# Reordering of the per-row PE work items, double-buffered context transposes, and the routing-rank matmuls moved into spare columns of the attention-output PSUM bank

A Trainium2 kernel in raw Bass, reviewed for correctness before it was run.

## The reference

~~~python
import numpy as np
import jax
import jax.numpy as jnp
def _softmax(x, axis=-1):
    return jax.nn.softmax(x, axis=axis)
def _gelu(x):
    return jax.nn.gelu(x, approximate=True)
def _silu(x):
    return jax.nn.silu(x)
def _sigmoid(x):
    return jax.nn.sigmoid(x)
def _layernorm(x, axis=-1, eps=1e-05):
    m = jnp.mean(x, axis=axis, keepdims=True)
    v = jnp.var(x, axis=axis, keepdims=True)
    return (x - m) / jnp.sqrt(v + eps)
def _scatter_add(tgt, idx, src, axis=0):
    return tgt.at[idx].add(src)
def _segment_sum(src, seg, n):
    return jax.ops.segment_sum(src, seg, n)
kernel_name = 'mk_xattn_ffn_d1_seqx_r4_7d5f06'
def setup_inputs(seed: int=0):
    np.random.seed(seed)
    _w = jnp.asarray
    def _rec_inputs():
        import jax
        import jax.numpy as jnp
        _rk = jax.random.key(seed)
        x = -0.0002928 + 1 * jax.random.normal(jax.random.fold_in(_rk, 1), (32, 256, 256), jnp.float32)
        _lenS = 256 - jax.random.randint(jax.random.fold_in(_rk, 7), (32,), 0, max(1, 256 // 4) + 1, jnp.int32)
        _lenS2 = 256 - jax.random.randint(jax.random.fold_in(_rk, 8), (32,), 0, max(1, 256 // 4) + 1, jnp.int32)
        _ctx_1024P = jax.random.normal(jax.random.fold_in(_rk, 11), (32, 16, 256), jnp.float32)
        _ctx_1024c = jax.random.dirichlet(jax.random.fold_in(_rk, 511), 0.3 * jnp.ones((16,), jnp.float32), (32, 256))
        _ctx_1024t = jnp.einsum('bsk,bkd->bsd', _ctx_1024c, _ctx_1024P)
        _ctx_1024t = _ctx_1024t * jax.lax.rsqrt(jnp.mean(jnp.square(_ctx_1024t)) + 1e-12) * 0.953939
        ctx_1024 = -1.39393e-06 + 0.999914 * (_ctx_1024t + 0.3 * jax.random.normal(jax.random.fold_in(_rk, 611), (32, 256, 256), jnp.float32))
        _validS = jnp.arange(256)[None, :] < _lenS[:, None]
        _validS2 = jnp.arange(256)[None, :] < _lenS2[:, None]
        _causal = jnp.tril(jnp.ones((256, 256), dtype=bool))
        mask_BxS2_bf0 = jnp.logical_not(jnp.ones((32, 256), dtype=bool))
        return (x, ctx_1024, mask_BxS2_bf0)
    x, ctx_1024, mask_BxS2_bf0 = _rec_inputs()
    def _L0_xattn_setup():
        import jax, jax.numpy as jnp
        import numpy as np
        DIM = 256
        HEADS = 16
        DIM_HEAD = 64
        INNER = HEADS * DIM_HEAD
        B, N = (2, 512)
        SCALE = DIM_HEAD ** (-0.5)
        key = jax.random.key(seed)
        ks = jax.random.split(key, 9)
        s_in = 1.0 / np.sqrt(DIM)
        s_inner = 1.0 / np.sqrt(INNER)
        return {'q': jax.random.normal(ks[0], (B, N, DIM), jnp.float32), 'k': jax.random.normal(ks[1], (B, N, DIM), jnp.float32), 'v': jax.random.normal(ks[2], (B, N, DIM), jnp.float32), 'Wq': jax.random.normal(ks[3], (DIM, INNER), jnp.float32) * s_in, 'Wk': jax.random.normal(ks[4], (DIM, INNER), jnp.float32) * s_in, 'Wv': jax.random.normal(ks[5], (DIM, INNER), jnp.float32) * s_in, 'Wo': jax.random.normal(ks[6], (INNER, DIM), jnp.float32) * s_inner, 'bo': jax.random.normal(ks[7], (DIM,), jnp.float32) * s_inner, 'mask': jnp.zeros((B, N), dtype=bool)}
    _L0_xattn_all = _L0_xattn_setup()
    _L0_xattn_in = {k: v for k, v in _L0_xattn_all.items() if k in ('Wq', 'Wk', 'Wv', 'Wo', 'bo')}
    del _L0_xattn_all
    def _L0_ffn_setup():
        import jax, jax.numpy as jnp
        import numpy as np
        B, K, D = (128, 32, 256)
        E = 32
        H = int(D * 0.25)
        def _rsqrt_uniform(key, shape, d):
            bound = d ** (-0.5)
            return jax.random.uniform(key, shape, jnp.float32, -bound, bound)
        key = jax.random.key(seed)
        ks = jax.random.split(key, 7)
        return {'x': jax.random.normal(ks[0], (B, K, D), jnp.float32), 'router_w': _rsqrt_uniform(ks[1], (E, D), D), 'router_b': _rsqrt_uniform(ks[2], (E,), D), 'weights1': _rsqrt_uniform(ks[3], (E, D, H), H), 'bias1': _rsqrt_uniform(ks[4], (E, H), H), 'weights2': _rsqrt_uniform(ks[5], (E, H, D), D), 'bias2': _rsqrt_uniform(ks[6], (E, D), D)}
    _L0_ffn_all = _L0_ffn_setup()
    _L0_ffn_in = {k: v for k, v in _L0_ffn_all.items() if k in ('router_w', 'router_b', 'weights1', 'bias1', 'weights2', 'bias2')}
    del _L0_ffn_all
    return {'x': x, 'ctx_1024': ctx_1024, 'mask_BxS2_bf0': mask_BxS2_bf0, 'L0_xattn_Wq': _L0_xattn_in['Wq'], 'L0_xattn_Wk': _L0_xattn_in['Wk'], 'L0_xattn_Wv': _L0_xattn_in['Wv'], 'L0_xattn_Wo': _L0_xattn_in['Wo'], 'L0_xattn_bo': _L0_xattn_in['bo'], 'L0_ffn_router_w': _L0_ffn_in['router_w'], 'L0_ffn_router_b': _L0_ffn_in['router_b'], 'L0_ffn_weights1': _L0_ffn_in['weights1'], 'L0_ffn_bias1': _L0_ffn_in['bias1'], 'L0_ffn_weights2': _L0_ffn_in['weights2'], 'L0_ffn_bias2': _L0_ffn_in['bias2']}
def reference(x, ctx_1024, mask_BxS2_bf0, L0_xattn_Wq, L0_xattn_Wk, L0_xattn_Wv, L0_xattn_Wo, L0_xattn_bo, L0_ffn_router_w, L0_ffn_router_b, L0_ffn_weights1, L0_ffn_bias1, L0_ffn_weights2, L0_ffn_bias2):
    import jax
    import jax.numpy as jnp
    def _L0_xattn_ref(q, k, v, Wq, Wk, Wv, Wo, bo, mask):
        import jax, jax.numpy as jnp
        import numpy as np
        DIM = 256
        HEADS = 16
        DIM_HEAD = 64
        INNER = HEADS * DIM_HEAD
        B, N = (2, 512)
        SCALE = DIM_HEAD ** (-0.5)
        b, n, _ = q.shape
        h, d = (HEADS, DIM_HEAD)
        def split_heads(x):
            return x.reshape(b, n, h, d).transpose(0, 2, 1, 3)
        qh = split_heads(q @ Wq)
        kh = split_heads(k @ Wk)
        vh = split_heads(v @ Wv)
        dots = jnp.einsum('bhid,bhjd->bhij', qh, kh) * SCALE
        mask_value = -jnp.finfo(dots.dtype).max
        dots = jnp.where(mask[:, None, None, :], mask_value, dots)
        causal = jnp.triu(jnp.ones((n, n), dtype=bool), k=1)
        dots = jnp.where(causal[None, None, :, :], mask_value, dots)
        attn = jax.nn.softmax(dots, axis=-1)
        out = jnp.einsum('bhij,bhjd->bhid', attn, vh)
        out = out.transpose(0, 2, 1, 3).reshape(b, n, h * d)
        return out @ Wo + bo
    def _L0_ffn_ref(x, router_w, router_b, weights1, bias1, weights2, bias2):
        import jax, jax.numpy as jnp
        import numpy as np
        B, K, D = (128, 32, 256)
        E = 32
        H = int(D * 0.25)
        def _rsqrt_uniform(key, shape, d):
            bound = d ** (-0.5)
            return jax.random.uniform(key, shape, jnp.float32, -bound, bound)
        b, k, d = x.shape
        x_flat = x.reshape(-1, d)
        n = x_flat.shape[0]
        logits = x_flat @ router_w.T + router_b
        routed_idx = jnp.argmax(logits, axis=-1)
        def expert_mlp(w1, b1, w2, b2):
            h = jax.nn.relu(x_flat @ w1 + b1)
            return jax.nn.relu(h @ w2 + b2)
        y_all = jax.vmap(expert_mlp)(weights1, bias1, weights2, bias2)
        out_flat = y_all[routed_idx, jnp.arange(n)]
        return out_flat.reshape(b, k, d)
    x = x + _L0_xattn_ref(_layernorm(x, axis=-1), ctx_1024, ctx_1024, L0_xattn_Wq, L0_xattn_Wk, L0_xattn_Wv, L0_xattn_Wo, L0_xattn_bo, mask_BxS2_bf0)
    x = x + _L0_ffn_ref(_layernorm(x, axis=-1), L0_ffn_router_w, L0_ffn_router_b, L0_ffn_weights1, L0_ffn_bias1, L0_ffn_weights2, L0_ffn_bias2)
    return x
_drawn_inputs = setup_inputs
def setup_inputs(seed=0):
    import zlib
    import numpy as np
    out = dict(_drawn_inputs(seed))
    spreads = {}
    factors = {'L0_ffn_bias1': 6.571}
    for name, (base, spread) in spreads.items():
        noise = np.random.default_rng([zlib.crc32(name.encode()), seed]).standard_normal(out[name].shape)
        drawn = base * np.exp(spread * noise) if base else spread * noise
        out[name] = jnp.asarray(drawn.astype(out[name].dtype))
    for name, factor in factors.items():
        out[name] = (out[name] * factor).astype(out[name].dtype)
    return out
~~~

## The kernel before

This version passed the check below.

Parts that the change does not touch are left out, as marked.

~~~python
import numpy as np
import concourse.bass as bass
import concourse.mybir as mybir
F32 = mybir.dt.float32
F32R = mybir.dt.float32r
BF16 = mybir.dt.bfloat16
I32 = mybir.dt.int32
U32 = mybir.dt.uint32
U8 = mybir.dt.uint8
ALU = mybir.AluOpType
ACT = mybir.ActivationFunctionType
AX = mybir.AxisListType
B, N, D, H, DH = 32, 256, 256, 16, 64
INNER = H * DH
E, FH = 32, 64
PAIRS = H // 2
STEPS = B * PAIRS
TOK = B * N
PAGES = (TOK - (E - 1) + 127) // 128 + (E - 1)
ROW = 260
C_MEAN, C_RSTD, C_ID, C_EXP = 256, 257, 258, 259
GRP = 5
NRT, NFW, NFX, NFO = 4, 12, 4, 8
NFH = 3
NGRP = PAGES // GRP
WCOL = 128 + 256 + 1
FLT_MAX = float(np.finfo(np.float32).max)
EPS = 1e-5
ITEMS = [("v", 2), ("v", 3), ("x2T", 0), ("xT", 0), ("cT", 0), ("lg", 0), ("v", 0), ("v", 1)]
AHEAD = 3
SLOTS = 4
NXR = 3
FIRST, LAST = -12, STEPS + 18
def items_of(i):
    row, k = i // PAIRS, i % PAIRS
    out = []
    if k == 7:
        out.append(("rk", row - 2, 0))
    if 0 <= i + AHEAD < STEPS:
        out.append(("qk", (i + AHEAD) // PAIRS, (i + AHEAD) % PAIRS))
    kind, idx = ITEMS[k]
    out.append((kind, row - 2 if kind in ("x2T", "lg") else row if kind == "v" and idx >= 2 else row + 1, idx))
    return [it for it in out if 0 <= it[1] < B]
def attention_ffn_kernel(nc, x, ctx, mask, wq, wk, wv, wo, bo, rwt, rb, fw, out):
    from contextlib import ExitStack
    x_v = x.rearrange("b (t p) d -> b p t d", p=128)
    c_v = ctx.rearrange("b (t p) d -> b p t d", p=128)
    out_v = out.rearrange("b n d -> (b n) d")
    order = [it for i in range(FIRST, LAST) for it in items_of(i)]
    seq = {it: n for n, it in enumerate(order)}
    with ExitStack() as c:
        def sb(name, shape, dt=F32):
            return c.enter_context(nc.sbuf_tensor(name, shape, dt))
        def sem(name):
            return c.enter_context(nc.semaphore(name))
        pages = nc.dram_tensor("pages", [PAGES * 128, ROW], F32, kind="Internal").ap()
        pages_g = pages.rearrange("(g p) c -> p g c", p=128)
        W = {n: (sb(n + "h", [128, 2, INNER], F32R), sb(n + "l", [128, 2, INNER], F32R)) for n in ("q", "k", "v")}
        WO = (sb("woh", [128, PAIRS, D], F32R), sb("wol", [128, PAIRS, D], F32R))
        RWT = sb("rwt", [128, 2, E])
        RB = sb("rb", [128, 2, E])
        BO = sb("bo", [128, 2, D])
        ident = sb("ident", [128, 128])
        tri = sb("tri", [128, 128], BF16)
        ones = sb("ones", [128, 128], BF16)
        iota = sb("iota", [128, E])
        iota_i = sb("iotai", [128, E], I32)
        mhalf = sb("mhalf", [128, 2])
        onesf = sb("onesf", [128, E])
        pre = sb("pre", [128, ROW])
        X = sb("x", [128, 2, 2, D])
        CT = sb("ct", [128, 2, 2, D])
        XBO = sb("xbo", [128, 2, 2, D])
        XH = sb("xh", [128, 2, D])
        XT = (sb("xth", [128, 2, 2, N], F32R), sb("xtl", [128, 2, 2, N], F32R))
        CTT = (sb("ctth", [128, 2, N], F32R), sb("cttl", [128, 2, N], F32R))
        QK = sb("qk", [128, SLOTS, 4, N], F32R)
        QK2 = sb("qk2", [128, SLOTS, 2, 2, N], F32R)
        V = sb("v", [128, 2, 2, INNER])
        PBT = sb("pbt", [128, 2, 2, 2, 386])
        PB, PT = PBT[:, 0, :, :, :], PBT[:, 1, :, :, :]
        OT = (sb("oth", [128, 2, N], F32R), sb("otl", [128, 2, N], F32R))
        MK = sb("mk", [128, 2, N], U8)
        MF = sb("mf", [128, N])
        MN = sb("mn", [128, N])
        M = sb("m", [128, 2, 384])
        DG = sb("dg", [128, 2, 128])
# ... lines 88 to 92 left out
        XR = sb("xr", [128, NXR, 2, ROW])
        XX = sb("xx", [128, 2, 2, D])
        XH2, X2T = XX[:, 0, :, :], XX[:, 1, :, :]
        LG = sb("lg", [128, 2, E])
# ... lines 97 to 99 left out
        OH = sb("oh", [128, 2, E], BF16)
        RK = sb("rk", [128, 2, E])
# ... lines 102 to 118 left out
        RT = [a.rearrange("p (g c) -> p g c", g=GRP) for a in parts(v_flat, GRP * ROW, 3) + parts(pbt_flat, GRP * ROW, 1)]
        FW = parts(pbt_flat, WCOL, 4, GRP * ROW) + parts(ct_flat, WCOL, 2) + parts(xbo_flat, WCOL, 2) + parts(xr_flat, WCOL, 4)
        FX = parts(xx_flat, D, 4)
        FXT, FHT = parts(x_flat, D, 2), parts(x_flat, 128, NFH, 2 * D)
        FO = [MF[:, :], MN[:, :], DG[:, :, :].rearrange("p j n -> p (j n)")] + parts(M[:, :, :].rearrange("p j n -> p (j n)"), D, 3) + parts(XH[:, :, :].rearrange("p t d -> p (t d)"), D, 2)
        PIECES = [("q", 0), ("k", 0), ("v", 0), ("q", 1), ("k", 1), ("v", 1), ("o", 0)]
        STG = [v_flat[:, 0:1024], v_flat[:, 1024:2048], pbt_flat[:, 0:1024], pbt_flat[:, 1024:2048], pbt_flat[:, 2048:3072],
               xx_flat[:, :], v_flat[:, 2048:4096]]
        def piece(k, part):
            n, half = PIECES[k]
            if n == "o":
                return STG[k].rearrange("p (c n) -> p c n", c=PAIRS), WO[part][:, :, :]
            return STG[k].rearrange("p (c n) -> p c n", c=2), W[n][part][:, :, half * 512:half * 512 + 512]
        PS = c.enter_context(nc.psum_tensor("ps", [128, 8, 512], F32))
        B_S, B_PT, B_O, B_WO, B_IT = 0, 2, 4, 5, 6
        l_w = [sem(f"l_w{k}") for k in range(len(PIECES))]
        l_qk = [sem(f"l_qk{j}") for j in range(SLOTS)]
        l_c = [sem(f"l_c{j}") for j in range(5)]
        l_x, l_ct, l_mk = ([sem(f"{n}{j}") for j in range(2)] for n in ("l_x", "l_ct", "l_mk"))
        l_pre = [sem(f"l_pre{j}") for j in range(NGRP)]
        p_s, p_it, p_pt, p_pv, p_wo = (sem(n) for n in ("p_s", "p_it", "p_pt", "p_pv", "p_wo"))
        a_w, a_ex, a_pt, a_oh, a_xt, a_ct, a_qk, a_v, a_x2t = (
            sem(n) for n in ("a_w", "a_ex", "a_pt", "a_oh", "a_xt", "a_ct", "a_qk", "a_v", "a_x2t"))
        (v_c, v_w, v_mx, v_rc, v_pn, v_ol, v_xt, v_ct, v_st, v_xh, v_dg, v_x2, v_s2, v_xh2, v_lg, v_oh, v_cn, v_sc, v_ad, v_t, v_ql, v_fx) = (
            sem(n) for n in ("v_c", "v_w", "v_mx", "v_rc", "v_pn", "v_ol", "v_xt", "v_ct", "v_st", "v_xh", "v_dg", "v_x2", "v_s2", "v_xh2",
                             "v_lg", "v_oh", "v_cn", "v_sc", "v_ad", "v_t", "v_ql", "v_fx"))
        g_c, g_rs, g_xb, g_m, g_r2, g_id, g_nd, g_a, g_t = (
            sem(n) for n in ("g_c", "g_rs", "g_xb", "g_m", "g_r2", "g_id", "g_nd", "g_a", "g_t"))
        g_sc = [[sem(f"g_sc{j}{t}") for t in range(2)] for j in range(NXR)]
        f_rt = [sem(f"f_rt{j}") for j in range(NRT)]
        f_w = [sem(f"f_w{j}") for j in range(NFW)]
        f_o = [sem(f"f_o{j}") for j in range(NFO)]
        fv_x, fp_t, fa_t, fp_h, fa_h, fp_y, fv_o, fv_1 = (
            sem(n) for n in ("fv_x", "fp_t", "fa_t", "fp_h", "fa_h", "fp_y", "fv_o", "fv_1"))
        def waiter(eng):
            seen = {}
            def need(s, n):
                if n > seen.get(s.name, 0):
                    seen[s.name] = n
                    eng.wait_ge(s, n)
            return need
        def evacuated(n):
            if n < 0:
                return []
            kind, b, idx = order[n]
            return {"xT": [(a_xt, b + 1), (v_xt, b + 1)], "cT": [(a_ct, b + 1), (v_ct, b + 1)],
                    "qk": [(a_qk, PAIRS * b + idx + 1), (v_ql, PAIRS * b + idx + 1)], "v": [(a_v, 4 * b + idx + 1)],
                    "x2T": [(a_x2t, b + 1)], "lg": [(v_lg, b + 1)], "rk": [(v_cn, 2 * b + 2)]}[kind]
        def bank_of(it):
            return B_IT + seq[it] % 2
        def jobs(i, k):
            b, r = divmod(i - k, PAIRS)
            return b if r == 0 and 0 <= b < B else None
        SPLITS = {-5: (0, 1), -3: (2,), -2: (3, 4), -1: (5, 6)}
        K_ST1, K_RS1, K_XH = -10, -9, -8
        K_LOAD, K_M, K_DG, K_XB = -13, -6, -4, -3
        K_X2, K_XH2, K_LG, K_PG, K_SCAN, K_ADDR = 11, 17, 21, 23, 24, 25
        block = c.enter_context(nc.Block())
        @block.sync
        def _(sp):
            need = waiter(sp)
            def load(b):
                j = b % 2
                if b >= 2:
                    need(v_xh, 2 * (b - 1))
                    need(g_xb, b - 1)
                sp.dma_start(X[:, j, :, :], x_v[b]).then_inc(l_x[j], 16)
                if b >= 2:
                    need(p_it, seq[("cT", b - 2, 0)] + 1)
                sp.dma_start(CT[:, j, :, :], c_v[b]).then_inc(l_ct[j], 16)
                if b >= 2:
                    need(g_m, 4 * (b - 1))
                sp.dma_start(MK[:, j, :], mask[b].partition_broadcast(128)).then_inc(l_mk[j], 16)
            def spread(i):
                j = i % SLOTS
                need(v_ql, i + 1)
                need(p_s, 2 * (i - SLOTS + 1))
                for h in range(2):
                    own, other = slice(64 * h, 64 * h + 64), slice(64 - 64 * h, 128 - 64 * h)
                    sp.dma_start(QK2[own, j, h, :, :].bitcast(F32), QK[own, j, 0:2, :].bitcast(F32)).then_inc(l_qk[j], 16)
                    sp.dma_start(QK2[other, j, h, :, :].bitcast(F32), QK[own, j, 0:4:3, :].bitcast(F32)).then_inc(l_qk[j], 16)
            def weights(k):
                n, half = PIECES[k]
                src = {"q": wq, "k": wk, "v": wv, "o": wo}[n].rearrange("(c p) n -> p c n", p=128)
                sp.dma_start(piece(k, 0)[0], src if n == "o" else src[:, :, half * 512:half * 512 + 512]).then_inc(l_w[k], 16)
            load(0)
            for k in range(len(PIECES)):
# ... lines 206 to 247 left out
        def _(pe):
            need = waiter(pe)
            need(g_c, 12)
            def product(dst, stat, mov, first, last):
                (sh, sl), (mh, ml) = stat, mov
                pe.matmul(dst, sh, mh, start=first, stop=False)
                pe.matmul(dst, sh, ml, start=False, stop=False)
                return pe.matmul(dst, sl, mh, start=False, stop=last)
            def item(it):
# ... lines 257 to 260 left out
                for s, v in evacuated(n - 2):
                    need(s, v)
                if kind in ("xT", "cT"):
                    if kind == "xT":
                        need(v_xh, 2 * (b + 1))
                        src = XH[:, :, :]
                    else:
                        need(l_ct[j], 16 * (b // 2 + 1))
                        src = CT[:, j, :, :]
                    for ch in range(2):
                        for t in range(2):
                            ins = pe.transpose(bank[:, ch * 256 + t * 128:ch * 256 + t * 128 + 128],
                                               src[:, t, ch * 128:ch * 128 + 128], ident[:, :])
                elif kind == "qk":
                    need(v_w, 2 if idx < 4 else 5)
                    need(v_xt, b + 1)
                    need(v_ct, b + 1)
                    for s, (w, a) in enumerate((("q", XT), ("k", CTT))):
                        for ch in range(2):
                            ins = product(bank[:, s * N:s * N + N],
                                          [t[:, ch, idx * 128:idx * 128 + 128] for t in W[w]],
                                          [t[:, j, ch, :] if w == "q" else t[:, ch, :] for t in a], ch == 0, ch == 1)
                elif kind == "v":
                    t, half = idx % 2, idx // 2
                    need(v_w, 3 if half == 0 else 6)
                    need(v_ct, b + 1)
                    for ch in range(2):
                        ins = product(bank, [a[:, ch, t * 128:t * 128 + 128] for a in CTT],
                                      [w[:, ch, half * 512:half * 512 + 512] for w in W["v"]], ch == 0, ch == 1)
                elif kind == "x2T":
                    need(v_xh2, 2 * (b + 1))
                    for ch in range(2):
                        for t in range(2):
                            ins = pe.transpose(bank[:, ch * 256 + t * 128:ch * 256 + t * 128 + 128],
                                               XH2[:, t, ch * 128:ch * 128 + 128], ident[:, :])
                elif kind == "lg":
                    need(l_c[2], 16)
                    need(a_x2t, b + 1)
                    for t in range(2):
                        for ch in range(2):
                            ins = pe.matmul(bank[:, t * E:t * E + E], X2T[:, ch, t * 128:t * 128 + 128], RWT[:, ch, :],
                                            start=ch == 0, stop=ch == 1)
                else:
                    need(v_oh, 2 * (b + 1))
                    pe.matmul(bank[:, 0:E], tri[:, :], OH[:, 0, :], start=True, stop=True)
                    pe.matmul(bank[:, E:2 * E], tri[:, :], OH[:, 1, :], start=True, stop=False)
                    pe.matmul(bank[:, E:2 * E], ones[:, :], OH[:, 0, :], start=False, stop=True)
                    pe.matmul(bank[:, 2 * E:3 * E], ones[:, :], OH[:, 0, :], start=True, stop=False)
                    ins = pe.matmul(bank[:, 2 * E:3 * E], ones[:, :], OH[:, 1, :], start=False, stop=True)
                ins.then_inc(p_it, 1)
            def scores(i):
                j = i % SLOTS
                need(l_qk[j], 64 * (i // SLOTS + 1))
                need(v_mx, 4 * i)
                for qb in range(2):
                    q, n = slice(qb * 128, qb * 128 + 128), 128 + 128 * qb
                    for h in range(2):
                        pe.matmul(PS[:, B_S + h, qb * 128:qb * 128 + n], QK2[:, j, h, 0, q], QK2[:, j, h, 1, 0:n], start=True, stop=False)
                    for h in range(2):
                        r = slice(64 * h, 64 * h + 64)
                        ins = pe.matmul(PS[:, B_S + h, qb * 128:qb * 128 + n], QK[r, j, 2, q], QK[r, j, 1, 0:n], start=False, stop=True)
                        if qb == 1:
                            ins.then_inc(p_s, 1)
            def transposes(i):
                for h in range(2):
                    need(v_pn, 4 * i + 2 * h + 2)
                    need(a_pt, 2 * (i - 1) + h + 1)
                    for k in range(3):
                        ins = pe.transpose(PS[:, B_PT + h, k * 128 + k // 2:k * 128 + k // 2 + 128],
                                           PB[:, i % 2, h, k * 128:k * 128 + 128], ident[:, :])
                    ins.then_inc(p_pt, 1)
            def values(i):
                b, p = divmod(i, PAIRS)
                j = b % 2
                need(a_oh, i)
                need(v_ol, i)
                need(a_pt, 2 * i + 2)
                need(v_c, 6)
                need(a_v, 4 * b + (2 if p < 4 else 4))
                for k in range(2):
                    for h in range(2):
                        col = (2 * p + h) * 64
                        ins = pe.matmul(PS[64 * h:64 * h + 64, B_O, 128 * k:N + 1], V[:, j, k, col:col + 64],
                                        PT[:, i % 2, h, 257 * k:257 + 129 * k], start=k == 0, stop=k == 1)
                ins.then_inc(p_pv, 1)
            def project(i):
                b, p = divmod(i, PAIRS)
                need(v_w, 7)
                need(a_oh, i + 1)
                need(v_ol, i + 1)
                if p == 0:
                    need(v_x2, b)
                for t in range(2):
                    (oh, ol), (wh, wl) = [a[:, i % 2, t * 128:t * 128 + 128] for a in OT], [w[:, p, :] for w in WO]
                    dst = PS[:, B_WO, t * D:t * D + D]
                    pe.matmul(dst, oh, wh, start=p == 0 and t == 0, stop=False, skip_group_check=True)
                    pe.matmul(dst, oh, wl, start=False, stop=False, skip_group_check=True)
                    ins = pe.matmul(dst, ol, wh, start=False, stop=p == PAIRS - 1, skip_group_check=True)
                ins.then_inc(p_wo, 1)
            for i in range(FIRST, LAST):
                its = items_of(i)
                if 0 <= i < STEPS:
                    scores(i)
                for it in its[:-1]:
                    item(it)
                if 0 <= i - 1 < STEPS:
                    transposes(i - 1)
                for it in its[-1:]:
                    item(it)
                if 0 <= i - 2 < STEPS:
                    values(i - 2)
                if 0 <= i - 3 < STEPS:
                    project(i - 3)
            def f_transposes(j):
                need(fv_x, j + 1)
                if j < 2:
                    need(v_mx, 4 * STEPS)
                need(fa_t, j - 1)
                for ch in range(2):
                    ins = pe.transpose(PS[:, j % 2, ch * 128:ch * 128 + 128], FX[j % NFX][:, ch * 128:ch * 128 + 128], ident[:, :])
                ins.then_inc(fp_t, 1)
            def f_hidden(j):
                need(fa_t, j + 1)
                need(f_w[j % NFW], 16 * (j // NFW + 1))
                need(fa_h, j - NFH + 1)
                for ch in range(2):
                    ins = pe.matmul(PS[0:FH, (2, 3, 6)[j % NFH], 0:128], FW[j % NFW][:, ch * FH:ch * FH + FH], FXT[j % 2][:, ch * 128:ch * 128 + 128],
                                    start=ch == 0, stop=ch == 1)
                ins.then_inc(fp_h, 1)
            def f_out(j):
                need(fa_h, j + 1)
                need(fv_o, j - 2)
                pe.matmul(PS[:, (4, 5, 7)[j % 3], 0:D], FHT[j % NFH][0:FH + 1, :], FW[j % NFW][0:FH + 1, 128:128 + D],
                          start=True, stop=True).then_inc(fp_y, 1)
            need(a_pt, 2 * STEPS)
            need(a_oh, STEPS)
            need(v_ol, STEPS)
            need(v_x2, B)
            need(fv_1, NFH)
# ... lines 400 to 406 left out
        @block.scalar
        def _(act):
            need = waiter(act)
            def split(k):
                need(l_w[k], 16)
                src, hi = piece(k, 0)
                act.copy(hi, src).then_inc(a_w, 1)
            def evacuate(it):
                kind, b, idx = it
                if kind in ("lg", "rk"):
                    return
                j = b % 2
                bank = PS[:, bank_of(it), :]
                need(p_it, seq[it] + 1)
                if kind == "xT":
                    act.copy(XT[0][:, j, :, :].rearrange("p c n -> p (c n)"), bank).then_inc(a_xt, 1)
                elif kind == "cT":
                    act.copy(CTT[0][:, :, :].rearrange("p c n -> p (c n)"), bank).then_inc(a_ct, 1)
                elif kind == "qk":
                    i = PAIRS * b + idx
                    need(p_s, 2 * (i - SLOTS + 1))
                    act.copy(QK[:, i % SLOTS, 0:2, :].rearrange("p s n -> p (s n)"), bank).then_inc(a_qk, 1)
                elif kind == "v":
                    need(v_w, 2 if b == 0 else 7)
                    t, half = idx % 2, idx // 2
                    act.copy(V[:, j, t, half * 512:half * 512 + 512], bank).then_inc(a_v, 1)
                else:
                    act.copy(X2T[:, :, :].rearrange("p c n -> p (c n)"), bank).then_inc(a_x2t, 1)
            for i in range(FIRST, LAST):
                its = items_of(i)
                for k in SPLITS.get(i, ()):
                    split(k)
                if 0 <= i - 3 < STEPS:
                    k = i - 3
                    need(v_fx, k + 1)
                    need(p_wo, k - 1)
                    act.copy(OT[0][:, k % 2, :], PS[:, B_O, 0:N]).then_inc(a_oh, 1)
                if 0 <= i < STEPS:
                    for h in range(2):
# ... lines 446 to 452 left out
                if 0 <= i - 1 < STEPS:
                    k = i - 1
                    for h in range(2):
                        need(p_pt, 2 * k + h + 1)
                        need(p_pv, k - 1)
                        need(v_w, 5)
                        act.copy(PT[:, k % 2, h, 0:385], PS[:, B_PT + h, 0:385]).then_inc(a_pt, 1)
                for it in its:
                    evacuate(it)
# ... lines 462 to 466 left out
            def f_xt(j):
                need(fp_t, j + 1)
                need(fp_h, j - 1)
                act.copy(FXT[j % 2], PS[:, j % 2, 0:D]).then_inc(fa_t, 1)
            need(p_it, len(order))
            need(fv_1, NFH)
# ... lines 473 to 478 left out
        def _(dve):
            need = waiter(dve)
            at = [0]
            def chain(ins):
                at[0] += 1
                ins.then_inc(v_t, 1)
                need(v_t, at[0])
            dve.memset(ones[:, :], 1.0).then_inc(v_c, 1)
            dve.memset(dg4[:, :, :], 0.0).then_inc(v_c, 1)
            dve.memset(cnt[:, :, :], 0.0).then_inc(v_c, 1)
            dve.memset(incl[:, :], 0.0).then_inc(v_c, 1)
            dve.memset(PS[:, B_PT:B_PT + 2, 256:257], 0.0).then_inc(v_c, 1)
            def split(k):
                need(a_w, k + 1)
                src, hi = piece(k, 0)
                dve.tensor_tensor(piece(k, 1)[1], src, hi.bitcast(F32), ALU.subtract).then_inc(v_w, 1)
            def qk_low(it):
                i = PAIRS * it[1] + it[2]
                need(a_qk, i + 1)
                dve.tensor_tensor(QK[:, i % SLOTS, 2:4, :].rearrange("p s n -> p (s n)"), PS[:, bank_of(it), :],
                                  QK[:, i % SLOTS, 0:2, :].rearrange("p s n -> p (s n)").bitcast(F32), ALU.subtract).then_inc(v_ql, 1)
            def low(it):
                kind, b, _i = it
                hi, lo, a, v = ([t[:, b % 2, :, :] for t in XT] + [a_xt, v_xt]) if kind == "xT" else ([t[:, :, :] for t in CTT] + [a_ct, v_ct])
                need(a, b + 1)
                dve.tensor_tensor(lo.rearrange("p c n -> p (c n)"), PS[:, bank_of(it), :],
                                  hi.rearrange("p c n -> p (c n)").bitcast(F32), ALU.subtract).then_inc(v, 1)
            def stats1(b):
                need(l_x[b % 2], 16 * (b // 2 + 1))
                need(g_rs, 2 * b)
                need(v_st, 4 * b)
                need(v_xh, 2 * b)
                for t in range(2):
                    dve.bn_stats(st1[:, t, :], X[:, b % 2, t, :]).then_inc(v_st, 1)
                for t in range(2):
                    need(v_st, 4 * b + t + 1)
                    dve.bn_aggr(mv1[:, t, :], st1[:, t, :]).then_inc(v_st, 1)
            def norm1(b):
                need(g_rs, 2 * (b + 1))
                need(v_st, 4 * (b + 1))
                if b >= 1:
                    need(p_it, seq[("xT", b - 1, 0)] + 1)
                for t in range(2):
                    dve.tensor_scalar(XH[:, t, :], X[:, b % 2, t, :], mv1[:, t, 0:1], rs1[:, t:t + 1],
                                      ALU.subtract, ALU.mult).then_inc(v_xh, 1)
            def degenerate(b):
                j = b % 2
                need(g_m, 4 * (b + 1))
                need(v_dg, 3 * b)
                need(v_fx, PAIRS * (b - 1))
                need(v_rc, 2 * PAIRS * (b - 1))
                dve.tensor_tensor_scan(DG[:, j, :], MF[:, 0:128], MF[:, 0:128], 1.0, ALU.mult, ALU.min).then_inc(v_dg, 1)
                dve.tensor_reduce(dgr[:, :], M[:, j, 0:128], AX.X, ALU.max).then_inc(v_dg, 1)
                need(v_dg, 3 * b + 2)
# ... lines 533 to 548 left out
            def normalise(i):
# ... lines 550 to 552 left out
                need(v_pn, 4 * (i - 1))
                dve.tensor_tensor(sd[:, j, :], sm[:, j, :], dg4[:, b % 2, :], ALU.add).then_inc(v_rc, 1)
                need(v_rc, 2 * i + 1)
                dve.reciprocal(rc[:, j, :], sd[:, j, :]).then_inc(v_rc, 1)
                need(v_rc, 2 * i + 2)
                for h in range(2):
                    for qb in range(2):
                        q = 2 * h + qb
                        buf = PB[:, j, h, qb * 128:128 + 256 * qb]
                        dve.tensor_scalar(buf, buf, rc[:, j, q:q + 1], None, ALU.mult).then_inc(v_pn, 1)
            def mean_rows(k):
                need(p_pv, k + 1)
                need(v_dg, 3 * (k // PAIRS + 1))
                dve.scalar_tensor_tensor(PS[:, B_O, 0:128], DG[:, k // PAIRS % 2, :], PS[:, B_O, N:N + 1], PS[:, B_O, 0:128],
                                         ALU.mult, ALU.add).then_inc(v_fx, 1)
            def o_low(k):
                need(a_oh, k + 1)
                dve.tensor_tensor(OT[1][:, k % 2, :], PS[:, B_O, 0:N], OT[0][:, k % 2, :].bitcast(F32), ALU.subtract).then_inc(v_ol, 1)
            def residual(b):
                j = b % NXR
                need(p_wo, PAIRS * (b + 1))
# ... lines 574 to 576 left out
                dve.tensor_tensor(XR[:, j, :, 0:D], PS[:, B_WO, :].rearrange("p (t d) -> p t d", t=2), XBO[:, b % 2, :, :],
                                  ALU.add).then_inc(v_x2, 1)
            def stats2(b):
                j = b % NXR
# ... lines 581 to 584 left out
                for t in range(2):
                    need(v_s2, 4 * b + t + 1)
                    dve.bn_aggr(XR[:, j, t, C_MEAN:C_RSTD + 1], st2[:, t, :]).then_inc(v_s2, 1)
            def norm2(b):
                j = b % NXR
                need(g_r2, 2 * (b + 1))
                need(v_s2, 4 * (b + 1))
                if b >= 1:
                    need(p_it, seq[("x2T", b - 1, 0)] + 1)
                for t in range(2):
                    dve.tensor_scalar(XH2[:, t, :], XR[:, j, t, 0:D], XR[:, j, t, C_MEAN:C_MEAN + 1], XR[:, j, t, C_RSTD:C_RSTD + 1],
                                      ALU.subtract, ALU.mult).then_inc(v_xh2, 1)
            def route(b):
                it = ("lg", b, 0)
                need(p_it, seq[it] + 1)
                need(l_c[3], 16)
                need(l_c[4], 16)
                dve.tensor_tensor(LG[:, :, :], PS[:, bank_of(it), 0:2 * E].rearrange("p (t e) -> p t e", t=2), RB[:, :, :],
                                  ALU.add).then_inc(v_lg, 1)
                need(v_lg, b + 1)
                need(v_ad, b)
                if b >= 1:
                    need(p_it, seq[("rk", b - 1, 0)] + 1)
                for t in range(2):
                    ins = dve.max(mx8[:, t, :], LG[:, t, :])
                    at[0] += 1
                    ins.then_inc(v_t, 1)
                need(v_t, at[0])
                for t in range(2):
                    ins = dve.max_index(ix8[:, t, :], mx8[:, t, :], LG[:, t, :])
                    at[0] += 1
                    ins.then_inc(v_t, 1)
                need(v_t, at[0])
                chain(dve.tensor_copy(ixf[:, :], ix8[:, :, 0]))
                for t in range(2):
                    dve.tensor_scalar(OH[:, t, :], iota[:, :], ixf[:, t:t + 1], None, ALU.is_equal).then_inc(v_oh, 1)
                chain(dve.tensor_copy(XR[:, b % NXR, :, C_EXP].bitcast(I32), ix8[:, :, 0]))
            def ranks(b):
                it = ("rk", b, 0)
                need(p_it, seq[it] + 1)
                need(g_a, b)
                need(v_cn, 2 * b)
                bank = PS[:, bank_of(it), :]
                old, new = cnt[:, b % 2, :], cnt[:, (b + 1) % 2, :]
                dve.tensor_tensor(RK[:, :, :], bank[:, 0:2 * E].rearrange("p (t e) -> p t e", t=2),
                                  old.unsqueeze(1).to_broadcast([128, 2, E]), ALU.add).then_inc(v_cn, 1)
                dve.tensor_tensor(new, bank[:, 2 * E:3 * E], old, ALU.add).then_inc(v_cn, 1)
                need(v_cn, 2 * b + 2)
            def scan(b):
                need(g_nd, b + 1)
                need(g_a, b)
                need(v_sc, 2 * b)
                dve.tensor_copy(pages_n[:, :], incl[:, E - 1:E]).then_inc(v_sc, 1)
                need(v_sc, 2 * b + 1)
                dve.tensor_tensor_scan(incl[:, :], onesf[:, :], need_t[:, :], pages_n[:, 0:1], ALU.mult, ALU.add).then_inc(v_sc, 1)
            def addresses(b):
                need(g_a, b + 1)
                if b >= 1:
                    for t in range(2):
                        need(g_sc[(b - 1) % NXR][t], 16 * ((b - 1) // NXR + 1))
                for t in range(2):
                    ins = dve.tensor_tensor_reduce(out=pg_s[:, t, :], in0=OH[:, t, :], in1=pg_a[:, t, :], scale=1.0, scalar=0.0,
                                                   op0=ALU.mult, op1=ALU.add, accum_out=adr[:, t:t + 1])
                    at[0] += 1
                    ins.then_inc(v_t, 1)
                need(v_t, at[0])
                dve.tensor_copy(adri[:, :], adr[:, :]).then_inc(v_ad, 1)
                need(v_ad, b + 1)
            need(g_c, 12)
            need(v_c, 5)
            EARLY = ((K_X2, residual), (K_XH, norm1), (K_XH2, norm2), (K_DG, degenerate), (K_PG, ranks), (K_SCAN, scan), (K_ADDR, addresses))
            LATE = ((K_X2, stats2), (K_ST1, stats1), (K_LG, route))
            def run_jobs(i, todo):
                for k, job in todo:
                    b = jobs(i, k)
                    if b is not None:
                        job(b)
            for i in range(FIRST, LAST):
                its = items_of(i)
                for k in SPLITS.get(i, ()):
                    split(k)
                if i == 0:
                    need(v_w, 7)
                    dve.memset(PT[:, :, :, 385:386], 1.0 / N).then_inc(v_c, 1)
                if 0 <= i - 3 < STEPS:
                    mean_rows(i - 3)
                if 0 <= i < STEPS:
                    masked(i)
                if 0 <= i - 3 < STEPS:
                    o_low(i - 3)
                run_jobs(i, EARLY)
                if 0 <= i < STEPS:
                    normalise(i)
                for it in its:
                    if it[0] == "qk":
                        qk_low(it)
                    elif it[0] in ("xT", "cT"):
                        low(it)
                run_jobs(i, LATE)
            def f_norm(j):
                g = j // GRP
# ... lines 686 to 690 left out
            def f_final(j):
                need(fp_y, j + 1)
                need(f_o[j % NFO], 16 * (j // NFO))
                dve.scalar_tensor_tensor(FO[j % NFO], PS[:, (4, 5, 7)[j % 3], 0:D], 0.0, RT[j // GRP % NRT][:, j % GRP, 0:D],
                                         ALU.max, ALU.add).then_inc(fv_o, 1)
            need(p_pv, STEPS)
            for k in range(NFH):
# ... lines 698 to 704 left out
        def _(gp):
# ... lines 706 to 734 left out
            def x_bias(b):
# ... lines 736 to 738 left out
                need(v_x2, b - 1)
                gp.tensor_tensor(XBO[:, b % 2, :, :], X[:, b % 2, :, :], BO[:, :, :], ALU.add).then_inc(g_xb, 1)
            def mask_tile(b):
                j = b % 2
# ... lines 743 to 746 left out
                need(g_m, 4 * b + 1)
                gp.tensor_scalar(MN[:, :], MF[:, :], -FLT_MAX, None, ALU.mult).then_inc(g_m, 1)
                need(g_m, 4 * b + 2)
                gp.affine_select(M[:, j, 0:128], MN[:, 0:128], [[-1, 128]], ALU.is_ge, -FLT_MAX, base=0,
# ... lines 751 to 754 left out
            def rstd2(b):
                j = b % NXR
                need(v_s2, 4 * (b + 1))
                gp.tensor_scalar(ve2[:, :], XR[:, j, :, C_RSTD], EPS, None, ALU.add).then_inc(g_r2, 1)
                need(g_r2, 2 * b + 1)
                gp.tensor_tensor(XR[:, j, :, C_RSTD], ve2[:, :], mhalf[:, :], ALU.pow).then_inc(g_r2, 1)
                gp.iota(XR[:, j, :, C_ID].bitcast(I32), [[128, 2]], base=N * b, channel_multiplier=1).then_inc(g_id, 1)
            def new_pages(b):
# ... lines 763 to 766 left out
                chain(gp.tensor_scalar(pg_n2[:, :], pg_d[:, :], 128.0, None, ALU.is_gt))
                gp.tensor_tensor(need_t[:, :], pg_n1[:, :], pg_n2[:, :], ALU.add).then_inc(g_nd, 1)
                need(g_nd, b + 1)
            def two(a):
                return a[:, :].unsqueeze(1).to_broadcast([128, 2, E])
            def place(b):
# ... lines 773 to 781 left out
                need(v_ad, b)
                gp.tensor_tensor(pg_a[:, :, :], pg_a0[:, :, :], pg_gd[:, :, :], ALU.add).then_inc(g_a, 1)
                need(g_a, b + 1)
                chain(gp.tensor_tensor(pg_nD[:, :], pg_n1[:, :], pg_D[:, :], ALU.mult))
# ... lines 786 to 788 left out
            def dispatch(b):
# ... lines 790 to 793 left out
                for t in range(2):
                    gp.indirect_dma_start(pages[:, :], bass.IndirectOffsetOnAxis(adri[:, t:t + 1], 0), XR[:, b % NXR, t, :], None,
                                          bounds_check=PAGES * 128 - 1, oob_is_err=False).then_inc(g_sc[b % NXR][t], 16)
            for i in range(FIRST, LAST):
                for k, job in ((K_RS1, rstd1), (K_M, mask_tile), (K_XB, x_bias), (K_X2, rstd2), (K_PG, new_pages),
# ... lines 799 to 802 left out
            for j in range(PAGES):
                need(fv_o, j + 1)
                gp.indirect_dma_start(out_v, bass.IndirectOffsetOnAxis(RT[j // GRP % NRT][:, j % GRP, C_ID:C_ID + 1].bitcast(I32), 0), FO[j % NFO], None,
                                      bounds_check=TOK - 1, oob_is_err=False).then_inc(f_o[j % NFO], 16)
_OUTS = [((B, N, D), "float32")]
def kernel(x, ctx_1024, mask_BxS2_bf0, L0_xattn_Wq, L0_xattn_Wk, L0_xattn_Wv, L0_xattn_Wo, L0_xattn_bo, L0_ffn_router_w,
# ... lines 809 to 823 left out
    for name, a in given.items():
        a = _np.ascontiguousarray(a)
        arrays[f"in_{name}_dram"] = a
        args.append(nc.dram_tensor(f"in_{name}_dram", a.shape, _mybir.dt.from_np(a.dtype), kind="ExternalInput").ap())
    for i, (shape, dtype) in enumerate(_OUTS):
        args.append(nc.dram_tensor(f"out_{i}_dram", shape, _mybir.dt.from_np(_np.dtype(dtype)), kind="ExternalOutput").ap())
# ... lines 830 to 833 left out
~~~

## The change

The change takes the `rk` rank matmuls out of the two rotating item banks, so in the main loop those banks serve only projections, transposes and router logits. The ranks now go to `RKP`, columns 320 to 415 of bank `B_O`, with their own semaphore `p_rk` and their own slot `K_RK` in the schedule. `xT` and `cT` are issued one step earlier and `x2T` two steps later. `CTT` gets a second buffer so that a row's context transpose can land before the previous row's last `qk` has read its own.

~~~diff
--- before.py
+++ after.py
@@ -25,18 +25,16 @@
 NGRP = PAGES // GRP
 WCOL = 128 + 256 + 1
 FLT_MAX = float(np.finfo(np.float32).max)
 EPS = 1e-5
-ITEMS = [("v", 2), ("v", 3), ("x2T", 0), ("xT", 0), ("cT", 0), ("lg", 0), ("v", 0), ("v", 1)]
+ITEMS = [("v", 2), ("v", 3), ("xT", 0), ("cT", 0), ("x2T", 0), ("lg", 0), ("v", 0), ("v", 1)]
 AHEAD = 3
 SLOTS = 4
 NXR = 3
 FIRST, LAST = -12, STEPS + 18
 def items_of(i):
     row, k = i // PAIRS, i % PAIRS
     out = []
-    if k == 7:
-        out.append(("rk", row - 2, 0))
     if 0 <= i + AHEAD < STEPS:
         out.append(("qk", (i + AHEAD) // PAIRS, (i + AHEAD) % PAIRS))
     kind, idx = ITEMS[k]
     out.append((kind, row - 2 if kind in ("x2T", "lg") else row if kind == "v" and idx >= 2 else row + 1, idx))
@@ -72,9 +70,9 @@
         CT = sb("ct", [128, 2, 2, D])
         XBO = sb("xbo", [128, 2, 2, D])
         XH = sb("xh", [128, 2, D])
         XT = (sb("xth", [128, 2, 2, N], F32R), sb("xtl", [128, 2, 2, N], F32R))
-        CTT = (sb("ctth", [128, 2, N], F32R), sb("cttl", [128, 2, N], F32R))
+        CTT = (sb("ctth", [128, 2, 2, N], F32R), sb("cttl", [128, 2, 2, N], F32R))
         QK = sb("qk", [128, SLOTS, 4, N], F32R)
         QK2 = sb("qk2", [128, SLOTS, 2, 2, N], F32R)
         V = sb("v", [128, 2, 2, INNER])
         PBT = sb("pbt", [128, 2, 2, 2, 386])
@@ -130,14 +128,15 @@
                 return STG[k].rearrange("p (c n) -> p c n", c=PAIRS), WO[part][:, :, :]
             return STG[k].rearrange("p (c n) -> p c n", c=2), W[n][part][:, :, half * 512:half * 512 + 512]
         PS = c.enter_context(nc.psum_tensor("ps", [128, 8, 512], F32))
         B_S, B_PT, B_O, B_WO, B_IT = 0, 2, 4, 5, 6
+        RKP = PS[:, B_O, 320:320 + 3 * E]
         l_w = [sem(f"l_w{k}") for k in range(len(PIECES))]
         l_qk = [sem(f"l_qk{j}") for j in range(SLOTS)]
         l_c = [sem(f"l_c{j}") for j in range(5)]
         l_x, l_ct, l_mk = ([sem(f"{n}{j}") for j in range(2)] for n in ("l_x", "l_ct", "l_mk"))
         l_pre = [sem(f"l_pre{j}") for j in range(NGRP)]
-        p_s, p_it, p_pt, p_pv, p_wo = (sem(n) for n in ("p_s", "p_it", "p_pt", "p_pv", "p_wo"))
+        p_s, p_it, p_pt, p_pv, p_wo, p_rk = (sem(n) for n in ("p_s", "p_it", "p_pt", "p_pv", "p_wo", "p_rk"))
         a_w, a_ex, a_pt, a_oh, a_xt, a_ct, a_qk, a_v, a_x2t = (
             sem(n) for n in ("a_w", "a_ex", "a_pt", "a_oh", "a_xt", "a_ct", "a_qk", "a_v", "a_x2t"))
         (v_c, v_w, v_mx, v_rc, v_pn, v_ol, v_xt, v_ct, v_st, v_xh, v_dg, v_x2, v_s2, v_xh2, v_lg, v_oh, v_cn, v_sc, v_ad, v_t, v_ql, v_fx) = (
             sem(n) for n in ("v_c", "v_w", "v_mx", "v_rc", "v_pn", "v_ol", "v_xt", "v_ct", "v_st", "v_xh", "v_dg", "v_x2", "v_s2", "v_xh2",
@@ -162,18 +161,18 @@
                 return []
             kind, b, idx = order[n]
             return {"xT": [(a_xt, b + 1), (v_xt, b + 1)], "cT": [(a_ct, b + 1), (v_ct, b + 1)],
                     "qk": [(a_qk, PAIRS * b + idx + 1), (v_ql, PAIRS * b + idx + 1)], "v": [(a_v, 4 * b + idx + 1)],
-                    "x2T": [(a_x2t, b + 1)], "lg": [(v_lg, b + 1)], "rk": [(v_cn, 2 * b + 2)]}[kind]
+                    "x2T": [(a_x2t, b + 1)], "lg": [(v_lg, b + 1)]}[kind]
         def bank_of(it):
             return B_IT + seq[it] % 2
         def jobs(i, k):
             b, r = divmod(i - k, PAIRS)
             return b if r == 0 and 0 <= b < B else None
         SPLITS = {-5: (0, 1), -3: (2,), -2: (3, 4), -1: (5, 6)}
         K_ST1, K_RS1, K_XH = -10, -9, -8
         K_LOAD, K_M, K_DG, K_XB = -13, -6, -4, -3
-        K_X2, K_XH2, K_LG, K_PG, K_SCAN, K_ADDR = 11, 17, 21, 23, 24, 25
+        K_X2, K_XH2, K_LG, K_RK, K_PG, K_SCAN, K_ADDR = 11, 19, 21, 22, 23, 24, 25
         block = c.enter_context(nc.Block())
         @block.sync
         def _(sp):
             need = waiter(sp)
@@ -278,15 +277,15 @@
                     for s, (w, a) in enumerate((("q", XT), ("k", CTT))):
                         for ch in range(2):
                             ins = product(bank[:, s * N:s * N + N],
                                           [t[:, ch, idx * 128:idx * 128 + 128] for t in W[w]],
-                                          [t[:, j, ch, :] if w == "q" else t[:, ch, :] for t in a], ch == 0, ch == 1)
+                                          [t[:, j, ch, :] for t in a], ch == 0, ch == 1)
                 elif kind == "v":
                     t, half = idx % 2, idx // 2
                     need(v_w, 3 if half == 0 else 6)
                     need(v_ct, b + 1)
                     for ch in range(2):
-                        ins = product(bank, [a[:, ch, t * 128:t * 128 + 128] for a in CTT],
+                        ins = product(bank, [a[:, j, ch, t * 128:t * 128 + 128] for a in CTT],
                                       [w[:, ch, half * 512:half * 512 + 512] for w in W["v"]], ch == 0, ch == 1)
                 elif kind == "x2T":
                     need(v_xh2, 2 * (b + 1))
                     for ch in range(2):
@@ -299,15 +298,8 @@
                     for t in range(2):
                         for ch in range(2):
                             ins = pe.matmul(bank[:, t * E:t * E + E], X2T[:, ch, t * 128:t * 128 + 128], RWT[:, ch, :],
                                             start=ch == 0, stop=ch == 1)
-                else:
-                    need(v_oh, 2 * (b + 1))
-                    pe.matmul(bank[:, 0:E], tri[:, :], OH[:, 0, :], start=True, stop=True)
-                    pe.matmul(bank[:, E:2 * E], tri[:, :], OH[:, 1, :], start=True, stop=False)
-                    pe.matmul(bank[:, E:2 * E], ones[:, :], OH[:, 0, :], start=False, stop=True)
-                    pe.matmul(bank[:, 2 * E:3 * E], ones[:, :], OH[:, 0, :], start=True, stop=False)
-                    ins = pe.matmul(bank[:, 2 * E:3 * E], ones[:, :], OH[:, 1, :], start=False, stop=True)
                 ins.then_inc(p_it, 1)
             def scores(i):
                 j = i % SLOTS
                 need(l_qk[j], 64 * (i // SLOTS + 1))
@@ -328,13 +320,24 @@
                     for k in range(3):
                         ins = pe.transpose(PS[:, B_PT + h, k * 128 + k // 2:k * 128 + k // 2 + 128],
                                            PB[:, i % 2, h, k * 128:k * 128 + 128], ident[:, :])
                     ins.then_inc(p_pt, 1)
+            def ranks_of(b):
+                i = min(PAIRS * b + K_RK - 2, STEPS)
+                need(v_oh, 2 * (b + 1))
+                need(a_oh, i)
+                need(v_ol, i)
+                pe.matmul(RKP[:, 0:E], tri[:, :], OH[:, 0, :], start=True, stop=True)
+                pe.matmul(RKP[:, E:2 * E], tri[:, :], OH[:, 1, :], start=True, stop=False)
+                pe.matmul(RKP[:, E:2 * E], ones[:, :], OH[:, 0, :], start=False, stop=True)
+                pe.matmul(RKP[:, 2 * E:3 * E], ones[:, :], OH[:, 0, :], start=True, stop=False)
+                pe.matmul(RKP[:, 2 * E:3 * E], ones[:, :], OH[:, 1, :], start=False, stop=True).then_inc(p_rk, 1)
             def values(i):
                 b, p = divmod(i, PAIRS)
                 j = b % 2
                 need(a_oh, i)
                 need(v_ol, i)
+                need(v_cn, 2 * ((i + 1 - K_RK) // PAIRS + 1))
                 need(a_pt, 2 * i + 2)
                 need(v_c, 6)
                 need(a_v, 4 * b + (2 if p < 4 else 4))
                 for k in range(2):
@@ -366,8 +369,11 @@
                 if 0 <= i - 1 < STEPS:
                     transposes(i - 1)
                 for it in its[-1:]:
                     item(it)
+                b = jobs(i, K_RK)
+                if b is not None:
+                    ranks_of(b)
                 if 0 <= i - 2 < STEPS:
                     values(i - 2)
                 if 0 <= i - 3 < STEPS:
                     project(i - 3)
@@ -412,17 +418,17 @@
                 src, hi = piece(k, 0)
                 act.copy(hi, src).then_inc(a_w, 1)
             def evacuate(it):
                 kind, b, idx = it
-                if kind in ("lg", "rk"):
+                if kind == "lg":
                     return
                 j = b % 2
                 bank = PS[:, bank_of(it), :]
                 need(p_it, seq[it] + 1)
                 if kind == "xT":
                     act.copy(XT[0][:, j, :, :].rearrange("p c n -> p (c n)"), bank).then_inc(a_xt, 1)
                 elif kind == "cT":
-                    act.copy(CTT[0][:, :, :].rearrange("p c n -> p (c n)"), bank).then_inc(a_ct, 1)
+                    act.copy(CTT[0][:, j, :, :].rearrange("p c n -> p (c n)"), bank).then_inc(a_ct, 1)
                 elif kind == "qk":
                     i = PAIRS * b + idx
                     need(p_s, 2 * (i - SLOTS + 1))
                     act.copy(QK[:, i % SLOTS, 0:2, :].rearrange("p s n -> p (s n)"), bank).then_inc(a_qk, 1)
@@ -498,9 +504,9 @@
                 dve.tensor_tensor(QK[:, i % SLOTS, 2:4, :].rearrange("p s n -> p (s n)"), PS[:, bank_of(it), :],
                                   QK[:, i % SLOTS, 0:2, :].rearrange("p s n -> p (s n)").bitcast(F32), ALU.subtract).then_inc(v_ql, 1)
             def low(it):
                 kind, b, _i = it
-                hi, lo, a, v = ([t[:, b % 2, :, :] for t in XT] + [a_xt, v_xt]) if kind == "xT" else ([t[:, :, :] for t in CTT] + [a_ct, v_ct])
+                hi, lo, a, v = [t[:, b % 2, :, :] for t in (XT if kind == "xT" else CTT)] + ([a_xt, v_xt] if kind == "xT" else [a_ct, v_ct])
                 need(a, b + 1)
                 dve.tensor_tensor(lo.rearrange("p c n -> p (c n)"), PS[:, bank_of(it), :],
                                   hi.rearrange("p c n -> p (c n)").bitcast(F32), ALU.subtract).then_inc(v, 1)
             def stats1(b):
@@ -602,10 +608,9 @@
                 dve.tensor_tensor(LG[:, :, :], PS[:, bank_of(it), 0:2 * E].rearrange("p (t e) -> p t e", t=2), RB[:, :, :],
                                   ALU.add).then_inc(v_lg, 1)
                 need(v_lg, b + 1)
                 need(v_ad, b)
-                if b >= 1:
-                    need(p_it, seq[("rk", b - 1, 0)] + 1)
+                need(p_rk, b)
                 for t in range(2):
                     ins = dve.max(mx8[:, t, :], LG[:, t, :])
                     at[0] += 1
                     ins.then_inc(v_t, 1)
@@ -619,17 +624,15 @@
                 for t in range(2):
                     dve.tensor_scalar(OH[:, t, :], iota[:, :], ixf[:, t:t + 1], None, ALU.is_equal).then_inc(v_oh, 1)
                 chain(dve.tensor_copy(XR[:, b % NXR, :, C_EXP].bitcast(I32), ix8[:, :, 0]))
             def ranks(b):
-                it = ("rk", b, 0)
-                need(p_it, seq[it] + 1)
+                need(p_rk, b + 1)
                 need(g_a, b)
                 need(v_cn, 2 * b)
-                bank = PS[:, bank_of(it), :]
                 old, new = cnt[:, b % 2, :], cnt[:, (b + 1) % 2, :]
-                dve.tensor_tensor(RK[:, :, :], bank[:, 0:2 * E].rearrange("p (t e) -> p t e", t=2),
+                dve.tensor_tensor(RK[:, :, :], RKP[:, 0:2 * E].rearrange("p (t e) -> p t e", t=2),
                                   old.unsqueeze(1).to_broadcast([128, 2, E]), ALU.add).then_inc(v_cn, 1)
-                dve.tensor_tensor(new, bank[:, 2 * E:3 * E], old, ALU.add).then_inc(v_cn, 1)
+                dve.tensor_tensor(new, RKP[:, 2 * E:3 * E], old, ALU.add).then_inc(v_cn, 1)
                 need(v_cn, 2 * b + 2)
             def scan(b):
                 need(g_nd, b + 1)
                 need(g_a, b)
@@ -651,9 +654,9 @@
                 dve.tensor_copy(adri[:, :], adr[:, :]).then_inc(v_ad, 1)
                 need(v_ad, b + 1)
             need(g_c, 12)
             need(v_c, 5)
-            EARLY = ((K_X2, residual), (K_XH, norm1), (K_XH2, norm2), (K_DG, degenerate), (K_PG, ranks), (K_SCAN, scan), (K_ADDR, addresses))
+            EARLY = ((K_X2, residual), (K_XH, norm1), (K_XH2, norm2), (K_DG, degenerate), (K_SCAN, scan), (K_ADDR, addresses))
             LATE = ((K_X2, stats2), (K_ST1, stats1), (K_LG, route))
             def run_jobs(i, todo):
                 for k, job in todo:
                     b = jobs(i, k)
@@ -665,8 +668,9 @@
                     split(k)
                 if i == 0:
                     need(v_w, 7)
                     dve.memset(PT[:, :, :, 385:386], 1.0 / N).then_inc(v_c, 1)
+                run_jobs(i, ((K_PG, ranks),))
                 if 0 <= i - 3 < STEPS:
                     mean_rows(i - 3)
                 if 0 <= i < STEPS:
                     masked(i)
~~~

## The check

The check is the build for the chip, then a run in the instruction-level simulator with its race detector on. The run must end, and the outputs must be finite and agree with the reference within bounds. The ways it can end:

A. it passes
B. a data race: two accesses to the same memory (SBUF, PSUM or DRAM) that nothing orders, a PSUM bank conflict among them
C. a semaphore race: a wait that different increments can meet, or an increment or clear that is not ordered with a wait and can change what the wait sees
D. deadlock or hang: instructions wait on each other for ever, whether the build finds the cycle, the simulator stops, or the run times out
E. NaN or inf turns up in an output or on the way
F. wrong values: finite, but they differ from the reference by more than the check allows
G. a read of memory that was never written or still holds another tile's data, or an access out of bounds
H. the build refuses the kernel: no space, an operand or instruction that the hardware rules do not allow, or a check of the builder such as low-precision accumulation
I. the chip stops the program with an error

## The review, before the run

**PSUM bank 4 (`B_O`), the new shared bank.** It now has these users:
- PE writes it in `values` (columns 0:257) and `ranks_of` (320:416).
- DVE uses it in `mean_rows`, `o_low` and `ranks`.
- ACT reads it in the `OT[0]` copy.

The columns are disjoint. The Trainium skill's PSUM page, however, makes the unit of conflict the bank and 32-partition quadrant, reads included. Every pair of engines therefore needs an order.

- `ranks_of(b)` after the earlier readers: it runs at PE step 8b+22 and waits for `a_oh` and `v_ol` ≥ 8b+20. Output 8b+19 has then been evacuated by both engines. Safe.
- ACT against DVE `ranks(b)`: the ACT copy of 8b+20 waits for `v_fx` ≥ 8b+21. That comes from `mean_rows(8b+20)`, which follows `ranks(b)` on DVE, and `ranks` ends with `need(v_cn, 2 * b + 2)`. Safe.
- PE `values` against DVE `ranks(b)`: the guard is `need(v_cn, 2 * ((i + 1 - K_RK) // PAIRS + 1))`. In step 8b+22 PE emits `ranks_of(b)` and then `values(i - 2)`, which is `values(8b+20)`.
  - The guard gives (8b+20+1−22)//8+1 = (8b−1)//8+1 = b, so it asks for `v_cn` ≥ 2b. That covers only `ranks(b-1)`.
  - `ranks(b)` raises `v_cn` to 2b+2. The first call that waits for it is `values(8b+21)`, one step late.
  - With b = 0, `values(20)` waits for `v_cn` ≥ 0, which is no wait. It follows `ranks_of(0)` immediately.

The search for another edge finds none. The other waits of `values(8b+20)` are `a_oh` and `v_ol` ≥ 8b+20, `a_pt` ≥ 2(8b+20)+2, `v_c` and `a_v`; all are met before DVE step 8b+23. In the other direction, `ranks(b)` waits for `p_rk` ≥ b+1, `g_a` and `v_cn`. DVE first asks for `p_pv` ≥ 8b+21 in `mean_rows(8b+20)`, which follows `ranks(b)`.

So PE writes bank 4, with `start=True` over all four quadrants, while DVE may be reading `RKP`. The overlap is plausible in time: `p_rk` releases DVE just as PE starts the `values` matmuls. A wait using `i + 2` would give b+1 and would not deadlock, because `ranks` precedes `mean_rows`.

**Rank accumulation.** The `start`/`stop` groups in `ranks_of` run one after another on an in-order PE and do not interleave with the groups in `values`. A `start` clears bits, not data, so the values survive.

**Reuse of `RKP` and `OH`.** `ranks_of(b+1)` waits for `v_oh` from `route(b+1)`, which comes after `ranks(b)` on DVE. This also covers b = 30 and 31, where no `values` remain. `need(p_rk, b)` in `route` protects `OH`. Safe.

**`CTT`.** `cT(b)` is at step 8b−5 and the last reader of row b−1, `qk(b-1,7)`, is at 8b−4. Hence the second buffer. Row b−2's readers precede `cT(b)` on PE. All writers and readers index `j` or `b % 2`. Safe.

**Schedule.**
- `norm2` at 8b+19, `x2T` at 8b+20, `lg` and `route` at 8b+21, ranks at 8b+22 and 8b+23: every producer comes first.
- `xT(b)` at 8b−6 follows `norm1` at 8b−8, and `qk(b,0)` at 8b−3 follows both transposes.
- The last `ranks` is at step 271, below `LAST` = 274. No wait cycle was found.

**Tail.** `f_out` also writes bank 4, but PE first waits for `fv_1`, which DVE raises after its main loop. Safe.

**Space and semaphores.** `CTT` adds 4 KiB per partition. The visible tensors total roughly 185 KB against about 208 KiB. One semaphore is added, about 125 in all. Increments match waits: `p_rk` once and `v_cn` twice per row.

**Numerics.** The same products are formed in the same precision.

The least trusted place is the `v_cn` wait in `values`.

A 12%, B 78%, C 1%, D 3%, E 1%, F 2%, G 1%, H 2%, I 0%

Forecast: B

## The result

The version failed with a data race.

~~~text
PsumBankConflict: PSUM bank conflict (core 0): DVE READ(ps) and the earlier PE WRITE(ps) both use PSUM bank 4, partitions 0-31, and nothing orders them: the earlier instruction is PE instruction #948 and engine DVE is only synchronized with PE instructions through #945. Two engines may not access one 2048-byte PSUM bank within the same 32-partition quadrant at the same time, reads included and whether or not their bytes overlap (here partitions 0-63 on PE and 0-127 on DVE): the bank is one single-ported RAM per partition and the hardware does not arbitrate. On trn2 the NEFF runs to completion and NRT reports TRAINIUM_NC_ERROR_TYPE_PSUM_COLLISION (NRT_EXEC_COMPLETED_WITH_ERR, code 1004), a colliding read can return corrupted data and a colliding Activation or DVE write is mostly dropped; measured for every pairing of a PE write, an Activation read or write and a DVE read or write in one block, clean across quadrants and across banks. Order the two with a semaphore wait, or put them on different banks. (neuron-cc's scheduler fences such pairs, in a pass concourse does not run; Tile serializes the accesses to each PSUM bank.)
Prior Instruction I-4690 :  PE Matmult out=[dt.float32@ps_set+2176:[[4096, 64], [1, 129]]] in=[dt.float32@pbt_set+1801:[[3088, 128], [1, 129]], dt.float32@v_set+1536:[[4096, 128], [1, 64]]] start_tensor_calc=False stop_tensor_calc=True tile_size=(128, 64) tile_position=(0, 0) 
Current Instruction I-24909 : DVE TensorTensor wait:S[p_rk]>=1 out=[dt.float32@rk_set:[[64, 128], [1, 64]]] in=[dt.float32@ps_set+2368:[[4096, 128], [1, 64]], dt.float32@cnt_set:[[64, 128], [0, 2], [1, 32]]] op=AluOpType.add  update:S[v_cn]++1
~~~

## The repair

A later version passed the same check. Against the failing version:

~~~diff
--- before.py
+++ after.py
@@ -620,18 +620,19 @@
                     at[0] += 1
                     ins.then_inc(v_t, 1)
                 need(v_t, at[0])
                 chain(dve.tensor_copy(ixf[:, :], ix8[:, :, 0]))
                 for t in range(2):
                     dve.tensor_scalar(OH[:, t, :], iota[:, :], ixf[:, t:t + 1], None, ALU.is_equal).then_inc(v_oh, 1)
                 chain(dve.tensor_copy(XR[:, b % NXR, :, C_EXP].bitcast(I32), ix8[:, :, 0]))
             def ranks(b):
                 need(p_rk, b + 1)
+                need(p_pv, min(PAIRS * b + K_RK - 1, STEPS))
                 need(g_a, b)
                 need(v_cn, 2 * b)
                 old, new = cnt[:, b % 2, :], cnt[:, (b + 1) % 2, :]
                 dve.tensor_tensor(RK[:, :, :], RKP[:, 0:2 * E].rearrange("p (t e) -> p t e", t=2),
                                   old.unsqueeze(1).to_broadcast([128, 2, E]), ALU.add).then_inc(v_cn, 1)
                 dve.tensor_tensor(new, RKP[:, 2 * E:3 * E], old, ALU.add).then_inc(v_cn, 1)
                 need(v_cn, 2 * b + 2)
             def scan(b):
                 need(g_nd, b + 1)
~~~

## Why

**The fault.** The change puts the rank matmuls into spare columns of the attention-output bank: `RKP = PS[:, B_O, 320:320 + 3 * E]`, with `B_O` = 4. The bytes are disjoint from those of `values`, which writes `PS[64 * h:64 * h + 64, B_O, 128 * k:N + 1]`. They still share bank 4 on the same partitions. DVE's `ranks(b)` reads `RKP` after `need(p_rk, b + 1)`, and nothing orders that read with the `values` call that follows `ranks_of` on PE.

**Where it sits.** `ranks_of(b)` runs at PE step 8b+22 and is followed in that step by `values(i - 2)`, which is `values(8b+20)`. Its guard is `need(v_cn, 2 * ((i + 1 - K_RK) // PAIRS + 1))`. For i = 8b+20 this is 2·((8b−1)//8+1) = 2b, which `ranks(b-1)` already satisfies. Only `values(8b+21)` asks for 2b+2. In the other direction, DVE first asks for `p_pv` ≥ 8b+21 in `mean_rows(8b+20)`, which the loop emits after `run_jobs(i, ((K_PG, ranks),))`. So `values(8b+20)` and `ranks(b)` are unordered in every row that still has such a `values`.

**The message.** These details identify the pair:
- DVE's read is at `ps_set+2368`. That is 2048+320, the start of `RKP`, and its wait `S[p_rk]>=1` makes it `ranks(0)`.
- PE's write is at `ps_set+2176`, which is 2048+128, so k = 1. It covers 64 partitions (h = 0).
- `v_set+1536` is V buffer 0, k = 1, column 512, so pair 4 of an even row. `values(20)`, row 2 pair 4, fits and is the call right after `ranks_of(0)`.
- If the matmuls are numbered consecutively, #945 is the last one of `ranks_of(0)`, which raises `p_rk`. Then #946 and #947 are k = 0, and #948 is k = 1, h = 0. That matches "only synchronized with PE instructions through #945".

**The repair.** It is one line in `ranks`: `need(p_pv, min(PAIRS * b + K_RK - 1, STEPS))`.
- It asks for `p_pv` ≥ 8b+21, so `values(8b+20)` has finished before DVE reads the bank.
- `p_pv` is raised by the last matmul of `values`. The Trainium skill's TensorE page says matmuls complete in program order, so the earlier three are covered too.
- The unchanged `v_cn` guard then holds `values(8b+21)` until `ranks(b)` is done. The read sits between two consecutive `values` calls, ordered on both sides.
- The `min` is for b = 30 and 31, where 8b+21 exceeds the 256 increments `p_pv` ever receives. Without it those waits could not be met.

The added wait closes no cycle. `values(8b+20)` needs `v_ol` only up to 8b+20, from `o_low(8b+19)` in DVE step 8b+22, and `ranks(b)` opens DVE step 8b+23. `mean_rows(8b+20)`, next on DVE when it exists, needs the same `p_pv` count anyway.

This is a real ordering, not a silencing. The later version differs only in that line and passed.

**Not involved.** The second `CTT` buffer, the new `ITEMS` order, `K_XH2` = 19 and the `need(p_rk, b)` in `route` are unchanged by the repair.

**Not settled.** The report shows one pair in one row; that the same gap exists in other rows follows from the arithmetic above. Moving the `values` guard one step earlier (`i + 2` in place of `i + 1`) would also order the pair. It was not run, and it would hold PE back rather than DVE.

## On a chip

It could do harm on a chip. The skill's PSUM page reports that a TensorE write and a VectorE read overlapping in one bank and quadrant raise `PSUM_COLLISION` (status 1004), even at disjoint columns, and that colliding reads mostly return wrong data. Here that would corrupt `RK` or the running counts; whether the two overlap in time on a given run is not shown.

## The review in hindsight

The review named the fault, the pair of instructions and the letter. What decided it was treating bank 4 as the unit of conflict although the columns are disjoint, and then putting a number into the guard: "(8b+20+1−22)//8+1 = (8b−1)//8+1 = b, so it asks for `v_cn` ≥ 2b". With b = 0 that is no wait at all, and `values(20)` fits the tool's operands.

It also checked the opposite direction, finding that DVE first asks for `p_pv` ≥ 8b+21 in `mean_rows`, after `ranks`. Without that step an ordering from the reader's side could still have existed.

The review offered a wait on the PE side. The repair that ran puts it on the DVE side, which leaves the existing guard correct as written. Both order the pair by the arithmetic; only the second was run.

## What to carry to other kernels

When a result is moved into spare columns of a PSUM bank already in use, list every engine that touches that bank and find an order for each pair of accesses from different engines, because disjoint columns give no protection within a bank and quadrant. Put the real trip numbers into each guard whose index is a quotient, starting with the first call emitted after the new write. A reader placed between two periodic writers needs two edges: the earlier writer finished before the read, and the later writer held until the read is done.
